# A change to a kernel

A Trainium2 kernel in raw Bass. Each change is traced through the code before it is run; then its result is given, and at the end why.

## The inputs

From the reference program:

~~~python
kernel_name = 'mk_seq_preln_d1_jaxref_r8_f59ed2'
_drawn_inputs = setup_inputs
def setup_inputs(seed: int=0):
    np.random.seed(seed)
    _w = jnp.asarray
    def _L0_attn_setup():
        import jax, jax.numpy as jnp
        import numpy as np
        NUM_HEADS = 16
        def _stablemax3_s(x):
            pos = 1.0 + x * (1.0 + 0.5 * x * (1.0 + x / 3.0))
            neg = 1.0 / (1.0 - x * (1.0 - 0.5 * x * (1.0 - x / 3.0)))
            return jnp.where(x >= 0, pos, neg)
        def stablemax3(logits, axis=-1):
            logits = logits - jnp.max(logits, axis=axis, keepdims=True)
            s = _stablemax3_s(logits)
            return s / jnp.sum(s, axis=axis, keepdims=True)
        key = jax.random.key(seed)
        k1, k2, k3 = jax.random.split(key, 3)
        B, S, D = (2, 256, 128)
        x = jax.random.normal(k1, (B, S, D), dtype=jnp.float32)
        w_qkv = jax.random.normal(k2, (3 * D, D), dtype=jnp.float32) * 0.02
        w_out = jax.random.normal(k3, (D, D), dtype=jnp.float32) * 0.02
        b_out = jnp.zeros((D,), dtype=jnp.float32)
        return {'x': x, 'w_qkv': w_qkv, 'w_out': w_out, 'b_out': b_out}
    _L0_attn_in = _L0_attn_setup()
    def _L0_ffn_setup():
        import jax, jax.numpy as jnp
        import numpy as np
        B, S, D, F, E, K = (4, 256, 128, 512, 4, 2)
        key = jax.random.key(seed)
        k = jax.random.split(key, 6)
        x = jax.random.normal(k[0], (B, S, D), jnp.float32)
        router_w = jax.random.normal(k[1], (D, E), jnp.float32) * D ** (-0.5)
        router_b = jnp.zeros((E,), jnp.float32)
        w1 = jax.random.normal(k[2], (E, D, F), jnp.float32) * 0.02
        w3 = jax.random.normal(k[3], (E, D, F), jnp.float32) * 0.02
        w2 = jax.random.normal(k[4], (E, F, D), jnp.float32) * 0.02
        return {'x': x, 'router_w': router_w, 'router_b': router_b, 'w1': w1, 'w3': w3, 'w2': w2}
    _L0_ffn_in = _L0_ffn_setup()
    _d = {'L0_attn_x': _L0_attn_in['x'], 'L0_attn_w_qkv': _L0_attn_in['w_qkv'], 'L0_attn_w_out': _L0_attn_in['w_out'], 'L0_attn_b_out': _L0_attn_in['b_out'], 'L0_ffn_router_w': _L0_ffn_in['router_w'], 'L0_ffn_router_b': _L0_ffn_in['router_b'], 'L0_ffn_w1': _L0_ffn_in['w1'], 'L0_ffn_w3': _L0_ffn_in['w3'], 'L0_ffn_w2': _L0_ffn_in['w2']}
    _x0 = _d['L0_attn_x']
    _d['L0_attn_x'] = jax.random.normal(jax.random.fold_in(jax.random.key(seed), 1), (32, 256, 128), dtype=_x0.dtype)
    del _x0
    return _d
def setup_inputs(seed=0):
    import zlib
    import numpy as np
    out = dict(_drawn_inputs(seed))
    spreads = {'L0_attn_b_out': (0.0, 0.1), 'L0_ffn_router_b': (0.0, 0.8)}
    factors = {'L0_attn_w_qkv': 8.0,
     'L0_attn_w_out': 8.0,
     'L0_ffn_router_w': 8.0,
     'L0_ffn_w1': 6.373,
     'L0_ffn_w3': 6.343,
     'L0_ffn_w2': 6.352}
    for name, (base, spread) in spreads.items():
        noise = np.random.default_rng([zlib.crc32(name.encode()), seed]).standard_normal(out[name].shape)
        drawn = base * np.exp(spread * noise) if base else spread * noise
        out[name] = jnp.asarray(drawn.astype(out[name].dtype))
    for name, factor in factors.items():
        out[name] = (out[name] * factor).astype(out[name].dtype)
    return out
~~~

## The kernel

This version passes the check below. Parts that the changes do not touch are left out, as marked.

~~~python
from contextlib import ExitStack
import numpy as np
import concourse.bass as bass
from concourse import mybir
P = 128
S = 256
D = 128
H = 16
NG = 4
E = 4
F = 512
TS = 256
PR = D + 2
F32 = mybir.dt.float32
F32R = mybir.dt.float32r
U32 = mybir.dt.uint32
I32 = mybir.dt.int32
ALU = mybir.AluOpType
ACT = mybir.ActivationFunctionType
AX = mybir.AxisListType
ROOT = 0.596071637983322
SQB = -1.5 * ROOT
QC = 2.0 / ROOT - ROOT * ROOT / 4.0
BIG23 = 8388608.0
def sizes(NB):
    return NB * S + TS, 2 * NB * S // TS + E - 1
def row_constants(NB):
    reg, nt = sizes(NB)
    parts = {
        "eoff": np.tile(np.arange(E) * reg, 4),
        "kval": np.repeat([0, 1], 16),
        "eval": np.tile(np.arange(E), 4),
# ... lines 33 to 36 left out
        "t4": np.repeat(np.arange(nt), E),
        "t256": TS * np.arange(nt),
    }
    at, n = {}, 0
# ... lines 41 to 44 left out
class Queues:
    def __init__(self, new_sem, rings):
        self.new_sem = new_sem
        self.rings = rings
        self.sems = {}
        self.value = {}
        self.count = {}
        self.q = {e: [] for e in ("sp", "pe", "act", "dve", "pool")}
    def sem_of(self, key):
        name = key[0]
        if name in self.rings:
            name = f"{name}_{key[1] % self.rings[name]}"
        if name not in self.sems:
            self.sems[name] = self.new_sem(f"s_{name}")
            self.count[name] = 0
        return name
    def put(self, eng, key, waits, fn, inc=1):
        sem = None
        if key is not None:
            sem = self.sem_of(key)
            self.count[sem] += inc
            assert key not in self.value, key
            self.value[key] = (sem, self.count[sem])
        self.q[eng].append((waits, fn, sem, inc))
    def dma(self, eng, key, waits, fn):
        self.put(eng, key, waits, fn, 16)
    def emit(self, name, eng):
# ... lines 72 to 98 left out
):
    NB = x.shape[0]
    SCALE = float(D // H) ** -0.5
    with ExitStack() as ctx:
        def sb(name, cols, dt=F32, rows=P):
            return ctx.enter_context(nc.sbuf_tensor(name, [rows, cols], dt))
        def sem(name):
            return ctx.enter_context(nc.semaphore(name))
        psum = ctx.enter_context(nc.psum_tensor("ps", [P, 4096], F32))
        UNIT = [psum[:, 1024 * i:1024 * (i + 1)] for i in range(3)]
        PO = psum[:, 3072:3584]
        PM = psum[:, 3584:4096]
        scr = nc.dram_tensor("scr_qk", [4, 2, P, 3 * S], F32, kind="Internal").ap()
        REG, NT = sizes(NB)
        NTOK = NB * S
        NP = NB // 2
        CROW, _ = row_constants(NB)
        slots = nc.dram_tensor("slots", [E * REG + TS, PR], F32, kind="Internal").ap()
        wscr = nc.dram_tensor("wscr", [E * P, 5 * F], F32, kind="Internal").ap()
        x1d = nc.dram_tensor("x1d", [NB, S, D], F32, kind="Internal").ap()
        zd = nc.dram_tensor("zd", [2 * NTOK, D], F32, kind="Internal").ap()
        scm = nc.dram_tensor("scr_m", [4, 2 * H, S], F32, kind="Internal").ap()
# ... lines 121 to 123 left out
        def cc(name):
            o, n = CROW[name]
            return crow[:, o:o + n]
# ... lines 127 to 132 left out
        X = [sb(f"X{i}", S) for i in range(8)]
        XN = [sb(f"XN{i}", S) for i in range(2)]
        XT = [sb(f"XT{i}", S) for i in range(4)]
        ST = [sb(f"ST{i}", 12) for i in range(2)]
        MV = [sb(f"MV{i}", 4) for i in range(2)]
        LR = [sb(f"LR{i}", 8) for i in range(2)]
        cst = sb("cst", 2)
        HL = [sb(f"HL{i}", 4 * S, F32R) for i in range(2)]
        KS = [sb(f"KS{i}", NG * S, F32R) for i in range(3)]
        QS = [sb(f"QS{i}", H * S, F32R) for i in range(3)]
        MN = [sb(f"MN{i}", 2 * H) for i in range(2)]
        MW = [sb(f"MW{i}", 2 * H) for i in range(2)]
        MH = [sb(f"MH{i}", 4 * H, F32R) for i in range(2)]
        MR = [sb(f"MR{i}", S, F32R, 2 * H) for i in range(2)]
        VA = [sb(f"VA{i}", 4 * 384) for i in range(2)]
        SQ = [sb(f"SQ{i}", 1024) for i in range(2)]
        T = [sb(f"T{i}", 2048) for i in range(4)]
        OS = [sb(f"OS{i}", 512) for i in range(2)]
        RC = [sb(f"RC{i}", 32) for i in range(2)]
        AT = [sb(f"AT{i}", S) for i in range(2)]
        ATT = [sb(f"ATT{i}", S) for i in range(2)]
        PL = [sb(f"PL{i}", 4 * PR) for i in range(2)]
        ST2 = [sb(f"ST2{i}", 12) for i in range(2)]
        MV2 = [sb(f"MV2{i}", 4) for i in range(2)]
        LR2 = [sb(f"LR2{i}", 8) for i in range(2)]
        X2T = [sb(f"X2T{i}", S) for i in range(2)]
        LG, RK, PS = sb("LG", 16), sb("RK", 16), sb("PS", 16)
        GT, EQ = sb("GT", 64), sb("EQ", 64)
        OH = [sb(f"OH{i}", 32) for i in range(2)]
        SEL = [sb(f"SEL{i}", 16) for i in range(2)]
        AC = sb("AC", 4 * (2 * NB + 1))
        TP, PT = sb("TP", 32), sb("PT", 32)
        LK, GE = sb("LK", 8), sb("GE", 12)
        GA = sb("GA", 4 * NB)
        IX = [sb(f"IX{i}", 8, U32) for i in range(2)]
        CN, DN, CU, DV = sb("CN", E), sb("DN", 5), sb("CU", 5), sb("DV", 4)
        FA, FL, CT, DC, VV = sb("FA", 4), sb("FL", 4), sb("CT", 20), sb("DC", 5), sb("VV", 5)
        GEQ, GP = sb("GEQ", 4 * NT), sb("GP", 4 * NT)
        BT, BU, EF = sb("BT", NT), sb("BU", NT), sb("EF", NT)
        TB = sb("TB", 2 * NT, I32)
        PX = sb("PX", 8, U32)
        PAD = sb("PAD", PR)
        WB = [sb(f"WB{i}", 5 * F, F32R) for i in range(2)]
        XG = [sb(f"XG{i}", 2 * PR) for i in range(3)]
        XH = [sb(f"XH{i}", TS, F32R) for i in range(2)]
        XL = [sb(f"XL{i}", TS, F32R) for i in range(2)]
        SI = [sb(f"SI{i}", 512) for i in range(2)]
        HH = [sb(f"HH{i}", 4 * TS) for i in range(2)]
        Y = [sb(f"Y{i}", TS) for i in range(2)]
        ZI = [sb(f"ZI{i}", 2, U32) for i in range(2)]
        Q = Queues(sem, {
            "x": 8, "qkw": 4, "kqd": 3, "kq": 3, "mrw": 4, "mrr": 4, "x1s": 8, "sc": 3, "wt": 2, "xg": 3, "z": 2,
            "fz": 3, "fx": 3, "out": 3})
        put, dma = Q.put, Q.dma
        def load(key, dst, src):
            dma("sp", key, [], lambda e: e.dma_start(dst, src))
        load(("sqs",), sqs[:, :], squares)
        load(("crow",), crow[:, :], rows[0].partition_broadcast(P))
        load(("rw",), rw[:, :], r_w)
        load(("rb",), rb[:, :], r_b.partition_broadcast(P))
        load(("wqk",), wqk[:, :], w_qk)
        load(("wv",), wv[:, :], w_v)
        load(("wo",), wo[:, :], w_o)
        load(("bo",), bo[:, :], b_o.partition_broadcast(P))
        put("dve", ("cst",), [], lambda e: [e.memset(cst[:, 0:1], -0.5), e.memset(cst[:, 1:2], -0.5)][-1])
        put("dve", ("wqs",), [("wqk",)],
            lambda e: e.tensor_scalar(wqk[:, D:], wqk[:, D:], -SCALE, None, ALU.mult))
        for i in range(3):
            put("pool", ("qzero", i), [], lambda e, i=i: e.memset(QS[i][:, :].bitcast(F32), 0.0))
            put("dve", ("kone", i), [], lambda e, i=i: e.memset(KS[i][96:P, :].bitcast(F32), 1.0))
        for i in range(2):
            put("dve", ("vzero", i), [], lambda e, i=i: e.memset(VA[i][:, :], 0.0))
            put("dve", ("vone", i), [("vzero", i)], lambda e, i=i: e.memset(
                VA[i][:, :].rearrange("p (a m c) -> p a m c", a=4, c=48)[:, :, :, 8:9], 1.0))
        Q.q["act"].append(([], lambda e: e.preload_act_table_set("natural_log_exp_and_others"), None, 0))
        def load_x(b):
            dma("sp", ("x", b), [("x1s", b - 8), ("xn2", b - 8, 1)] if b >= 8 else [], lambda e: e.dma_start(
                X[b % 8][:, :].rearrange("p (t d) -> p t d", t=2), x[b].rearrange("(t p) d -> p t d", p=P)))
        def ln_stats(b):
            st, mv, X_ = ST[b % 2], MV[b % 2], X[b % 8]
            for t in range(2):
                put("dve", ("lst", b, t), [("x", b)],
                    lambda e, t=t: e.bn_stats(st[:, 6 * t:6 * t + 6], X_[:, D * t:D * t + D]))
            for t in range(2):
                put("dve", ("lag", b, t), [("lst", b, t), ("lrs", b - 2) if b >= 2 else None],
                    lambda e, t=t: e.bn_aggr(mv[:, 2 * t:2 * t + 2], st[:, 6 * t:6 * t + 6]))
        def ln_norm(b):
# ... lines 220 to 231 left out
            put("pool", ("xb", b), [("bo",), ("xn", b, 1)],
                lambda e: e.tensor_tensor(X_[:, :].rearrange("p (t d) -> p t d", t=2),
                                          X_[:, :].rearrange("p (t d) -> p t d", t=2),
                                          bo[:, :].unsqueeze(1).to_broadcast([P, 2, D]), ALU.add))
        misc_free = [None]
        def qk(b):
            xt, hl = XT[b % 4], HL[b % 2]
            hlf = hl[:, :].bitcast(F32)
            def pe(e):
                e.matmul(PM[:, 0:S], wqk[:, 0:D], xt[:, :], start=True, stop=True)
                return e.matmul(PM[:, S:2 * S], wqk[:, D:], xt[:, :], start=True, stop=True)
            put("pe", ("qkp", b), [("xT", b), ("wqs",), misc_free[0]], pe)
            put("act", ("hi", b), [("qkp", b), ("qkw", b - 2) if b >= 2 else None],
                lambda e: e.copy(hl[:, S:3 * S], PM[:, :]))
            put("dve", ("lo", b), [("hi", b)],
                lambda e: e.tensor_tensor(
                    bass.AP(hl[:, :].tensor, 0, [[4 * S, P], [3 * S, 2], [1, S]]),
                    PM[:, :].rearrange("p (a t) -> p a t", a=2),
                    hlf[:, S:3 * S].rearrange("p (a t) -> p a t", a=2), ALU.subtract))
            misc_free[0] = ("lo", b)
        def qk_move(b):
            hl, ks, qs = HL[b % 2], KS[b % 3], QS[b % 3]
            sc = scr[b % 4]
            o, KQ = sc.offset, P * 3 * S
            def w1(e):
                return e.dma_start(bass.AP(sc.tensor, o, [[3 * S, P], [KQ + S, 2], [1, 2 * S]]),
                                   hl[:, :].bitcast(F32).rearrange("p (a c) -> p a c", a=2))
            def w2(e):
                return e.dma_start(bass.AP(sc.tensor, o + 2 * S, [[3 * S, P], [KQ - 2 * S, 2], [1, S]]),
                                   hl[:, S:3 * S].bitcast(F32).rearrange("p (a c) -> p a c", a=2))
            dma("sp", ("qkw", 2 * b), [("hi", b), ("lo", b)] + ([("kq", b - 4)] if b >= 4 else []), w1)
            dma("sp", ("qkw", 2 * b + 1), [], w2)
            w = [("qkw", 2 * b), ("qkw", 2 * b + 1), ("qzero", b % 3), ("kone", b % 3)]
            w += [("W", b - 3, 7)] if b >= 3 else []
            def rk(e):
                return e.dma_start(ks[0:96, :].bitcast(F32).rearrange("p (g t) -> p g t", g=NG),
                                   bass.AP(sc.tensor, o, [[S, 96], [32 * 3 * S, NG], [1, S]]))
            def rq(j):
                return lambda e: e.dma_start(
                    qs[24 * j:24 * j + 24, :].bitcast(F32).rearrange("p (g j s) -> p g j s", g=NG, j=4)[:, :, j, :],
                    bass.AP(sc.tensor, o + KQ + j * 24 * S, [[S, 24], [32 * 3 * S, NG], [1, S]]))
            dma("sp", ("kqd", b), w, rk)
            for j in range(4):
                dma("sp", ("kq", b) if j == 3 else ("kqd", b, j), [], rq(j))
        units = []
        def unit(key):
            n = len(units)
            units.append(key)
            return UNIT[n % 3], (units[n - 3] if n >= 3 else None)
        def S_pe(b, u):
            g, st = u // 2, u % 2
            ps, free = unit(("mn", b, u))
            ks, qs = KS[b % 3], QS[b % 3]
            def pe(e):
                for j in range(4):
                    r = e.matmul(ps[:, S * j:S * j + S],
                                 qs[0:96, (4 * g + j) * S + st * P:(4 * g + j) * S + st * P + P],
                                 ks[0:96, S * g:S * g + S], start=True, stop=True)
                return r
            put("pe", ("S", b, u), [("kqd", b, 2), ("kq", b), free], pe)
            return ps
        def S_dve(b, u, ps):
            g, st = u // 2, u % 2
            put("dve", ("mn", b, u), [("S", b, u), ("mw", b - 2) if b >= 2 else None],
                lambda e: e.tensor_reduce(MN[b % 2][:, H * st + 4 * g:H * st + 4 * g + 4],
                                          ps.rearrange("p (j t) -> p j t", j=4), AX.X, ALU.min))
        def m_split(b):
            mn, mw, mh = MN[b % 2], MW[b % 2], MH[b % 2]
            mhr = mh[:, :].rearrange("p (t c h) -> p t c h", t=2, c=2)
            put("pool", ("mw", b), [("mn", b, 7), ("mlo", b - 2) if b >= 2 else None],
                lambda e: e.tensor_scalar(mw[:, :], mn[:, :], -1.0, 1.0 + ROOT, ALU.mult, ALU.add))
            put("dve", ("mhi", b), [("mw", b), ("mT", b - 2) if b >= 2 else None],
                lambda e: e.tensor_copy(mhr[:, :, 0, :], mw[:, :].rearrange("p (t h) -> p t h", t=2)))
            put("dve", ("mlo", b), [("mhi", b)],
                lambda e: e.tensor_tensor(mhr[:, :, 1, :], mw[:, :].rearrange("p (t h) -> p t h", t=2),
                                          mhr[:, :, 0, :].bitcast(F32), ALU.subtract))
        def m_rows(b):
            mh, mr = MH[b % 2], MR[b % 2]
            def pe(e):
                for t in range(2):
                    r = e.transpose(PM[0:32, P * t:P * t + P], mh[:, 32 * t:32 * t + 32].bitcast(F32), idn)
                return r
            put("pe", ("mT", b), [("mlo", b), misc_free[0]], pe)
            put("act", ("mr", b), [("mT", b), ("mrw", b - 2) if b >= 2 else None],
                lambda e: e.copy(mr[:, :], PM[0:32, 0:S]))
            misc_free[0] = ("mr", b)
            dma("sp", ("mrw", b), [("mr", b), ("mrr", b - 4) if b >= 4 else None],
                lambda e: e.dma_start(scm[b % 4], mr[:, :].bitcast(F32)))
            dma("sp", ("mrr", b), [("mrw", b)],
                lambda e: e.dma_start(QS[b % 3][96:98, :].bitcast(F32), scm[b % 4].rearrange("(c h) s -> c (h s)", c=2)))
        def W_pe(b, u):
            g, tt = u // 2, u % 2
            ps, free = unit(("T", b, u))
            ks, qs = KS[b % 3], QS[b % 3]
            def pe(e):
                for j in range(2):
                    r = e.matmul(ps[:, 512 * j:512 * j + 512], ks[:, S * g + P * tt:S * g + P * tt + P],
                                 qs[:, (4 * g + 2 * j) * S:(4 * g + 2 * j + 2) * S], start=True, stop=True)
                return r
            put("pe", ("W", b, u), [("mrr", b), free], pe)
            return ps
        def W_act(b, u, ps):
            n = 8 * b + u
            put("act", ("sq", n), [("W", b, u), ("T", (n - 2) // 8, (n - 2) % 8) if n >= 2 else None],
                lambda e: e.activation(SQ[n % 2][:, :], ps, ACT.Square, bias=SQB))
        def W_dve(b, u, ps):
            n = 8 * b + u
            g, tt = u // 2, u % 2
            gi = 4 * b + g
            put("dve", ("T", b, u), [("sq", n), ("PV", gi - 4) if gi >= 4 else None],
                lambda e: e.scalar_tensor_tensor(T[gi % 4][:, 1024 * tt:1024 * tt + 1024], SQ[n % 2][:, :], QC, ps,
                                                 ALU.add, ALU.mult))
        def ln_(b, g):
            gi = 4 * b + g
            put("act", ("ln", gi), [("T", b, 2 * g + 1)],
                lambda e: e.activation(T[gi % 4][:, :], T[gi % 4][:, :], ACT.Ln))
        def exp_(b, g):
            gi = 4 * b + g
            put("act", ("ex", gi), [("ln", gi)],
                lambda e: e.activation(T[gi % 4][:, :], T[gi % 4][:, :], ACT.Exp, scale=-1.0))
        def vx(b, b3):
            def pe(e):
                if b is not None:
                    for t in range(2):
                        r = e.matmul(PM[:, D * t:D * t + D], XT[b % 4][:, P * t:P * t + P], wv[:, :],
                                     start=True, stop=True)
                if b3 is not None:
                    for t in range(2):
                        r = e.transpose(PM[:, S + D * t:S + D * t + D], XN[b3 % 2][:, D * t:D * t + D], idn)
                return r
            wt = [misc_free[0]]
            if b is not None:
                wt += [("xT", b), ("wv",)]
            if b3 is not None:
                wt += [("xn", b3, 1), ("sqs",)]
            it = b if b is not None else b3 - 3
            put("pe", ("vxp", it), wt, pe)
            if b is not None:
                va = VA[b % 2]
                put("act", ("v", b), [("vxp", it), ("vone", b % 2), ("PV", 4 * b - 5) if b >= 2 else None],
                    lambda e: e.copy(va[:, :].rearrange("p (a m c) -> p a m c", a=4, c=48)[:, :, :, 0:8],
                                     PM[:, 0:S].rearrange("p (a m c) -> p a m c", a=4, c=8)))
                misc_free[0] = ("v", b)
            if b3 is not None:
                put("act", ("xT", b3), [("vxp", it), ("vxp", b3 - 4) if b3 >= 4 else None],
                    lambda e: e.copy(XT[b3 % 4][:, :], PM[:, S:2 * S]))
                misc_free[0] = ("xT", b3)
        def PV(b, g):
            gi = 4 * b + g
            va, t_ = VA[b % 2], T[gi % 4]
            half, i = g // 2, g % 2
            def pe(e):
                for tt in range(2):
                    for j in range(4):
                        c = (2 * tt + half) * 384 + 96 * j + 32 * i
                        r = e.matmul(PO[32 * j:32 * j + 32, S * half:S * half + S], va[:, c:c + 32],
                                     t_[:, 1024 * tt + S * j:1024 * tt + S * j + S],
                                     start=(i == 0 and tt == 0), stop=(i == 1 and tt == 1),
                                     skip_group_check=True, tile_position=(0, 32 * j))
                return r
            put("pe", ("PV", gi), [("ex", gi), ("v", b), ("os", b - 1) if b >= 1 else None], pe)
        def o_evac(b):
            put("act", ("os", b), [("PV", 4 * b + 3), ("oT", b - 2) if b >= 2 else None],
                lambda e: e.copy(OS[b % 2][:, :], PO))
        def o_norm(b):
            def pe(e):
                for c in range(4):
                    d = 2 * (c % 2) + c // 2
                    r = e.transpose(PM[:, P * d:P * d + P], OS[b % 2][:, P * c:P * c + P], idn)
                return r
# ... lines 402 to 409 left out
        def a_T(b):
            def pe(e):
                for t in range(2):
                    r = e.transpose(PM[:, P * t:P * t + P], AT[b % 2][:, P * t:P * t + P], idn)
                return r
            put("pe", ("aT", b), [("at", b), misc_free[0]], pe)
            put("act", ("att", b), [("aT", b), ("pr", b - 2) if b >= 2 else None],
                lambda e: e.copy(ATT[b % 2][:, :], PM[:, 0:S]))
            misc_free[0] = ("att", b)
        def proj(b):
            def pe(e):
                for t in range(2):
                    r = e.matmul(PM[:, D * t:D * t + D], ATT[b % 2][:, P * t:P * t + P], wo[:, :],
                                 start=True, stop=True)
                return r
            put("pe", ("pr", b), [("att", b), ("wo",), misc_free[0]], pe)
            put("dve", ("x1", b), [("pr", b), ("xb", b)],
                lambda e: e.tensor_tensor(X[b % 8][:, :], PM[:, 0:S], X[b % 8][:, :], ALU.add))
            misc_free[0] = ("x1", b)
        def store(b):
            dma("sp", ("x1s", b), [("x1", b)],
                lambda e: e.dma_start(x1d[b].rearrange("(t p) d -> p t d", p=P),
                                      X[b % 8][:, :].rearrange("p (t d) -> p t d", t=2)))
# ... lines 433 to 445 left out
        for x_ in range(E):
            dma("sp", ("w2d", x_), [], lambda e, x_=x_: e.dma_start(
                wscr[P * x_:P * x_ + P, 4 * F:5 * F].rearrange("f (c d) -> f c d", c=4),
                w2[x_].rearrange("(c f) d -> f c d", f=P)))
        prep = [("wh", 1), ("wo2", 1)]
        prep_w = prep + [("w2d", E - 1)]
        put("dve", ("z0",), [], lambda e: e.memset(AC[:, 0:E], 0.0))
        put("dve", ("z1",), [], lambda e: e.memset(DN[:, :], 0.0))
        put("dve", ("pd0",), [], lambda e: e.memset(PAD[:, :], 0.0))
        put("dve", ("pd1",), [("pd0",)], lambda e: e.memset(PAD[:, D:D + 1], 4.0 * NTOK))
        for a in range(2):
            dma("sp", ("pad", a), [("pd1",)], lambda e, a=a: e.dma_start(
                slots[E * REG + P * a:E * REG + P * a + P, :], PAD[:, :]))
        def ln2_stats(b):
            st, mv, X_ = ST2[b % 2], MV2[b % 2], X[b % 8]
            for t in range(2):
                put("dve", ("lst2", b, t), [("x1", b)],
                    lambda e, t=t: e.bn_stats(st[:, 6 * t:6 * t + 6], X_[:, D * t:D * t + D]))
            for t in range(2):
                put("dve", ("lag2", b, t), [("lst2", b, t), ("lrs2", b - 2) if b >= 2 else None],
                    lambda e, t=t: e.bn_aggr(mv[:, 2 * t:2 * t + 2], st[:, 6 * t:6 * t + 6]))
        def ln2_norm(b):
# ... lines 468 to 473 left out
            put("pool", ("lrs2", b), [("lve2", b), ("cst",)],
                lambda e: e.tensor_tensor(lr[:, 4:6], lr[:, 0:2], cst[:, :], ALU.pow))
            sent = [("sc", p - 2, 7)] if p >= 2 else []
            for t in range(2):
                q = 2 * (b % 2) + t
                put("pool", ("xn2", b, t), [("lrs2", b), ("lnm2", b), ("x2p", b - 4) if b >= 4 else None] + sent,
                    lambda e, t=t, q=q: e.tensor_scalar(pl[:, PR * q:PR * q + D], X_[:, D * t:D * t + D],
                                                        lr[:, 2 + t:3 + t], lr[:, 4 + t:5 + t], ALU.add, ALU.mult))
                put("pool", ("tok", b, t), [("sqs",)],
                    lambda e, t=t, q=q: e.tensor_scalar(pl[:, PR * q + D:PR * q + D + 1], iot, 2.0,
                                                        2.0 * (b * S + t * P), ALU.mult, ALU.add))
        def x2T(b):
            pl, xt = PL[b // 2 % 2], X2T[b % 2]
            def pe(e):
                for t in range(2):
                    q = 2 * (b % 2) + t
                    r = e.transpose(PM[:, D * t:D * t + D], pl[:, PR * q:PR * q + D], idn)
                return r
            put("pe", ("x2p", b), [("xn2", b, 1), misc_free[0]], pe)
            put("act", ("x2T", b), [("x2p", b), ("rp", b // 2 - 1) if b >= 2 else None],
                lambda e: e.copy(xt[:, :], PM[:, 0:S]))
            misc_free[0] = ("x2T", b)
        def rt(p, name, waits, fn):
            put("dve", ("rt", p, name), [("rt", p, w) if isinstance(w, str) else w for w in waits], fn)
        def lrt(*a):
            slow["dve"].append(lambda: rt(*a))
        def lput(eng, *a):
            slow[eng].append(lambda: put(eng, *a))
        def whole(fn):
            def f(e):
                with nc.allow_low_precision(reason="whole numbers below 2^24"):
                    return fn(e)
            return f
        slow = {"dve": [], "pool": []}
        def some(eng, n):
            for _ in range(min(n, len(slow[eng]))):
                slow[eng].pop(0)()
        def before(p, name):
            return ("rt", p - 1, name) if p else None
        def router(p):
            def pe(e):
                for q in range(4):
                    r = e.matmul(PM[:, E * q:E * q + E], X2T[q // 2][:, P * (q % 2):P * (q % 2) + P],
                                 rw[:, :], start=True, stop=True)
                return r
            put("pe", ("rp", p), [("x2T", 2 * p), ("x2T", 2 * p + 1), ("rw",), misc_free[0]], pe)
            rt(p, "lg", [("rp", p), ("rb",), before(p, "lo")],
               lambda e: e.tensor_tensor(LG[:, :].rearrange("p (q e) -> p q e", e=E),
                                         PM[:, 0:16].rearrange("p (q e) -> p q e", e=E),
                                         rb[:, :].unsqueeze(1).to_broadcast([P, 4, E]), ALU.add))
            misc_free[0] = ("rt", p, "lg")
        def choices(p):
            oh, sel, pl = OH[p % 2], SEL[p % 2], PL[p % 2]
# ... lines 527 to 545 left out
            def earlier():
                for q in range(4):
                    n = 4 * p + q
                    put("pool", ("ac", n), [("rt", p, "sel"), ("z0",), ("ac", n - 1) if n else None],
                        lambda e, n=n, q=q: e.tensor_tensor(AC[:, E * n + E:E * n + 2 * E], AC[:, E * n:E * n + E],
                                                            sel[:, E * q:E * q + E], ALU.add))
            slow["dve"].append(earlier)
            lrt(p, "fe", ["oh", before(p, "lk")],
               lambda e: e.tensor_tensor(TP[:, 0:16], oh[:, 0:16], cc("eval"), ALU.mult))
            sent = [("sc", p - 2, 7)] if p >= 2 else []
            lrt(p, "e0", ["fe"] + sent,
               lambda e: e.tensor_reduce(pl[:, :].rearrange("p (q c) -> p q c", q=4)[:, :, PR - 1],
                                         TP[:, 0:16].rearrange("p (q e) -> p q e", e=E), AX.X, ALU.add))
            lrt(p, "lo", ["e0"],
# ... lines 560 to 567 left out
        def places(p):
            oh, sel, pl, ix = OH[p % 2], SEL[p % 2], PL[p % 2], IX[p % 2]
            ga = GA[:, :].rearrange("p (q k) -> p q k", k=2)[:, 4 * p:4 * p + 4, :]
            def pe(e):
                e.matmul(PM[:, 16:20], one, AC[:, 16 * p + 16:16 * p + 20], start=True, stop=True)
                e.matmul(PM[:, 0:16], one, AC[:, 16 * p:16 * p + 16], start=True, stop=False)
                return e.matmul(PM[:, 0:16], tri, sel[:, :], start=False, stop=True)
            put("pe", ("pp", p), [("ac", 4 * p + 3), ("rt", p, "sel"), misc_free[0]], pe)
            rt(p, "ps", [("pp", p), before(p, "pt")],
               lambda e: e.tensor_tensor(PS[:, :], PM[:, 0:16], cc("eoff"), ALU.add))
            rt(p, "cn", [("pp", p)],
               lambda e: e.tensor_copy(CN[:, :], PM[:, 16:20]))
            misc_free[0] = ("rt", p, "cn")
            lrt(p, "pt", ["ps", before(p, "sm")],
               lambda e: e.tensor_tensor(PT[:, :].rearrange("p (k a) -> p k a", k=2),
                                         oh[:, :].rearrange("p (k a) -> p k a", k=2),
                                         PS[:, :].unsqueeze(1).to_broadcast([P, 2, 16]), ALU.mult))
            sent = [("sc", p - 2, 7)] if p >= 2 else []
            lrt(p, "sm", ["pt"] + sent,
               whole(lambda e: e.tensor_reduce(ix[:, :], PT[:, :].rearrange("p (a e) -> p a e", e=E),
                                               AX.X, ALU.add)))
            def send():
                for i in range(8):
                    k, q = i // 4, i % 4
                    lput("pool", ("sc", p, i), [("rt", p, "sm"), ("rt", p, "e0"), ("tok", 2 * p + 1, 1)],
                         lambda e, k=k, q=q: e.indirect_dma_start(
                             out=slots[:, :], in_=pl[:, PR * q:PR * q + PR], in_offset=None,
                             out_offset=bass.IndirectOffsetOnAxis(ap=ix[:, 4 * k + q:4 * k + q + 1], axis=0)), 16)
            slow["dve"].append(send)
# ... lines 597 to 600 left out
        def schedule(s, p, t0, n, last):
            def st(name, waits, fn):
                put("dve", ("sd", s, name), [("sd", s, w) if isinstance(w, str) else w for w in waits], fn)
            prev = ("sd", s - 1, "dn") if s else ("z1",)
            st("fa", [("rt", p, "cn"), prev],
               lambda e: e.tensor_scalar(FA[:, :], CN[:, :], 1.0 / TS, (0.5 if last else -0.5) * (TS - 1) / TS,
                                         ALU.mult, ALU.add))
            st("fb", ["fa"], lambda e: e.tensor_scalar(FL[:, :], FA[:, :], BIG23, BIG23, ALU.add, ALU.subtract))
            st("av", ["fb"], lambda e: e.tensor_tensor(FA[:, :], FL[:, :], DN[:, 0:4], ALU.subtract))
            st("ct", ["av", ("crow",)],
               lambda e: e.tensor_tensor(CT[:, :].rearrange("p (a c) -> p a c", c=4),
                                         FA[:, :].unsqueeze(1).to_broadcast([P, 5, 4]),
                                         cc("tri5").rearrange("p (a c) -> p a c", c=4), ALU.mult))
            st("cu", ["ct"], lambda e: e.tensor_reduce(CU[:, :], CT[:, :].rearrange("p (a c) -> p a c", c=4),
                                                       AX.X, ALU.add))
            st("cm", ["cu"], lambda e: e.tensor_scalar(CU[:, :], CU[:, :], float(n), None, ALU.min))
            st("dc", ["cm"], lambda e: e.tensor_tensor(DC[:, :], DN[:, :], CU[:, :], ALU.subtract))
            st("vv", ["dc"], lambda e: e.scalar_tensor_tensor(VV[:, :], DC[:, :], float(TS), cc("reg5"),
                                                              ALU.mult, ALU.add))
            st("dv", ["vv"], lambda e: e.tensor_tensor(DV[:, :], VV[:, 1:5], VV[:, 0:4], ALU.subtract))
            ge = GEQ[:, 0:4 * n].rearrange("p (t c) -> p t c", c=4)
            gp = GP[:, 0:4 * n].rearrange("p (t c) -> p t c", c=4)
            st("ge", ["cm"],
               lambda e: e.tensor_tensor(ge, CU[:, 1:5].unsqueeze(1).to_broadcast([P, n, 4]),
                                         cc("t4")[:, 0:4 * n].rearrange("p (t c) -> p t c", c=4), ALU.is_le))
            st("gp", ["ge", "dv"],
               lambda e: e.tensor_tensor(gp, ge, DV[:, :].unsqueeze(1).to_broadcast([P, n, 4]), ALU.mult))
            st("bt", ["gp"], lambda e: e.tensor_reduce(BT[:, 0:n], gp, AX.X, ALU.add))
            st("bu", ["bt", "vv"],
               lambda e: e.scalar_tensor_tensor(BU[:, 0:n], BT[:, 0:n], VV[:, 0:1], cc("t256")[:, 0:n],
                                                ALU.add, ALU.add))
            st("base", ["bu"],
               lambda e: e.tensor_scalar(TB[:, t0:t0 + n], BU[:, 0:n], float(E * REG), None, ALU.min))
            st("ef", ["ge"], lambda e: e.tensor_reduce(EF[:, t0:t0 + n], ge, AX.X, ALU.add))
            st("wb", ["ef"],
               lambda e: e.tensor_scalar(TB[:, NT + t0:NT + t0 + n], EF[:, t0:t0 + n], float(E - 1), float(P),
                                         ALU.min, ALU.mult))
            st("dd", ["dc"], lambda e: e.tensor_tensor(DN[:, 0:4], DC[:, 0:4], CU[:, 1:5], ALU.add))
            put("dve", ("sd", s, "dn"), [("sd", s, "dd"), ("sd", s, "wb"), ("sd", s, "base")],
                lambda e: e.memset(DN[:, 4:5], 0.0))
        def pads(p):
            put("dve", ("px",), [("rt", p, "cn"), ("crow",), ("sqs",)],
                lambda e: e.scalar_tensor_tensor(PX[:, :].rearrange("p (a e) -> p a e", a=2),
                                                 CN[:, :].unsqueeze(1).to_broadcast([P, 2, 4]), iot,
                                                 cc("pad8").rearrange("p (a e) -> p a e", a=2), ALU.add, ALU.add))
            for i in range(8):
                dma("pool", ("pw", i), [("px",), ("pd1",)],
                    lambda e, i=i: e.indirect_dma_start(
                        out=slots[:, :], out_offset=bass.IndirectOffsetOnAxis(ap=PX[:, i:i + 1], axis=0),
                        in_=PAD[:, :], in_offset=None))
        def tile_load(k, s, filled):
            wb, xg = WB[k % 2], XG[k % 3]
            def ldx(e):
                v = e.value_load(TB[0:1, k:k + 1], min_val=0, max_val=E * REG)
                return e.dma_start(xg[:, :].rearrange("p (a c) -> p a c", a=2),
                                   slots[bass.ds(v, TS), :].rearrange("(a p) c -> p a c", p=P))
            def ldw(e):
                v = e.value_load(TB[0:1, NT + k:NT + k + 1], min_val=0, max_val=(E - 1) * P)
                return e.dma_start(wb[:, :].bitcast(F32), wscr[bass.ds(v, P), :])
            dma("sp", ("wt", k), [("sd", s, "dn"), ("yp", k - 2) if k >= 2 else None] + prep_w, ldw)
            dma("sp", ("xg", k), [("zi", k - 3) if k >= 3 else None, ("pad", 1)] + filled, ldx)
        def tile_T(k):
            xg, xh, xl = XG[k % 3], XH[k % 2], XL[k % 2]
            def pe(e):
                for a in range(2):
                    r = e.transpose(PM[:, P * a:P * a + P], xg[:, PR * a:PR * a + D], idn)
                return r
            put("pe", ("gT", k), [("xg", k), misc_free[0]], pe)
            put("act", ("xh", k), [("gT", k), ("hp", k - 2, 1) if k >= 2 else None],
                lambda e: e.copy(xh[:, :], PM[:, 0:TS]))
            put("dve", ("xl", k), [("xh", k)],
                lambda e: e.tensor_tensor(xl[:, :], PM[:, 0:TS], xh[:, :].bitcast(F32), ALU.subtract))
            misc_free[0] = ("xl", k)
            put("dve", ("zi", k), [("xg", k), ("z", k - 2, 1) if k >= 2 else None],
                lambda e: e.scalar_tensor_tensor(
                    ZI[k % 2][:, :], xg[:, :].rearrange("p (a c) -> p a c", a=2)[:, :, PR - 1], EF[:, k:k + 1],
                    xg[:, :].rearrange("p (a c) -> p a c", a=2)[:, :, D], ALU.not_equal, ALU.add))
        def tile_h(k, half):
            ps, free = unit(("hh", k, half))
            wb, xh, xl, n = WB[k % 2], XH[k % 2], XL[k % 2], 2 * k + half
            def pe(e):
                for m in range(2):
                    for c in range(2):
                        o = ps[:, 512 * m + TS * c:512 * m + TS * c + TS]
                        col = 2 * F * m + P * (2 * half + c)
                        wh, wl = wb[:, col:col + P], wb[:, col + F:col + F + P]
                        e.matmul(o, wh, xh[:, :], start=True, stop=False, skip_group_check=True)
                        e.matmul(o, wh, xl[:, :], start=False, stop=False, skip_group_check=True)
                        r = e.matmul(o, wl, xh[:, :], start=False, stop=True, skip_group_check=True)
                return r
            put("pe", ("hp", k, half), [("xh", k), ("xl", k), ("wt", k), free], pe)
            put("act", ("si", n), [("hp", k, half), ("hh", (n - 2) // 2, n % 2) if n >= 2 else None],
                lambda e: e.activation(SI[n % 2][:, :], ps[:, 0:512], ACT.Silu))
            put("dve", ("hh", k, half), [("si", n), ("yp", k - 2) if k >= 2 else None],
                lambda e: e.tensor_tensor(HH[k % 2][:, 512 * half:512 * half + 512], SI[n % 2][:, :], ps[:, 512:1024],
                                          ALU.mult))
        def tile_y(k):
            wb, h = WB[k % 2], HH[k % 2]
            def pe(e):
                for a in range(2):
                    for c in range(4):
                        r = e.matmul(PM[:, D * a:D * a + D], h[:, TS * c + P * a:TS * c + P * a + P],
                                     wb[:, 4 * F + D * c:4 * F + D * c + D].bitcast(F32),
                                     start=(c == 0), stop=(c == 3), skip_group_check=True)
                return r
            put("pe", ("yp", k), [("hh", k, 0), ("hh", k, 1), misc_free[0]], pe)
            put("dve", ("y", k), [("yp", k)] + ([("z", k - 2, 1)] if k >= 2 else []),
                lambda e: e.tensor_copy(Y[k % 2][:, :], PM[:, 0:TS]))
            misc_free[0] = ("y", k)
            for a in range(2):
                dma("pool", ("z", k, a), [("y", k), ("zi", k)],
                    lambda e, a=a: e.indirect_dma_start(
                        out=zd[:, :], out_offset=bass.IndirectOffsetOnAxis(ap=ZI[k % 2][:, a:a + 1], axis=0),
                        in_=Y[k % 2][:, D * a:D * a + D], in_offset=None,
                        bounds_check=2 * NTOK - 1, oob_is_err=False))
        def combine(c, zs):
            zb = T[c % 3][:, :]
            xb = (SQ[0][:, :], SQ[1][:, :], T[3][:, 0:1024])[c % 3]
            w = [("out", c - 3)] if c >= 3 else [("PV", 4 * NB - 1)]
            dma("sp", ("fx", c), w + [("x1s", b) for b in range(4 * c, 4 * c + 4)],
                lambda e: e.dma_start(xb.rearrange("p (q d) -> p q d", q=8),
                                      x1d[4 * c:4 * c + 4].rearrange("b (t p) d -> p (b t) d", p=P)))
            dma("sp", ("fz", c), zs,
                lambda e: e.dma_start(zb.rearrange("p (q d) -> p q d", q=8),
                                      zd[8 * P * 2 * c:8 * P * 2 * (c + 1), :].rearrange("(q p k) d -> p q (k d)", p=P, k=2)))
            for k in range(2):
                for q in range(8):
                    g = 2 * (8 * c + q) + k
                    put("dve", ("fo", c, k, q), [("fz", c), ("fx", c), ("fo", c, 0, q) if k else None],
                        lambda e, k=k, q=q, g=g: e.scalar_tensor_tensor(
                            xb[:, D * q:D * q + D], zb[:, 2 * D * q + D * k:2 * D * q + D * k + D], GA[:, g:g + 1],
                            xb[:, D * q:D * q + D], ALU.mult, ALU.add))
            dma("sp", ("out", c), [("fo", c, 1, 7)],
                lambda e: e.dma_start(out[4 * c:4 * c + 4].rearrange("b (t p) d -> p (b t) d", p=P),
                                      xb.rearrange("p (q d) -> p q d", q=8)))
        LEAD = 14
        for i in range(-4, NB + 5):
            for k in range(8):
                has = lambda b: 0 <= b < NB
                n = 8 * i + k + LEAD
                sbt, su = n // 8, n % 8
# ... lines 742 to 773 left out
                    a_T(i - 1)
                if k == 7 and has(i - 1):
                    proj(i - 1)
                    store(i - 1)
                if k % 2 == 0:
                    pb, pg = (i, k // 2 - 2) if k >= 4 else (i - 1, k // 2 + 2)
                    if has(pb):
                        PV(pb, pg)
                if k % 2 == 0 and has(i if k >= 2 else i - 1):
                    ln_(*((i, k // 2 - 1) if k >= 2 else (i - 1, 3)))
                if k % 2 == 1 and has(i if k >= 3 else i - 1):
                    exp_(*((i, k // 2 - 1) if k >= 3 else (i - 1, 3)))
                if has(sbt):
                    S_dve(sbt, su, sps)
                if k == 6 and has(i + 4):
                    ln_stats(i + 4)
                    ln_norm(i + 4)
                if k == 0 and has(i - 2):
                    ln2_stats(i - 2)
                    ln2_norm(i - 2)
                if k == 2 and has(i + 1):
                    m_split(i + 1)
                if k == 3 and has(i - 1):
                    o_evac(i - 1)
        some("dve", 99)
        some("pool", 99)
        Q.q["act"].append(([], lambda e: e.preload_act_table_set("silu_and_others"), None, 0))
        pads(NP - 1)
        schedule(0, NP - 1, 0, NT, True)
        filled = [("sc", p, 7) for p in range(max(0, NP - 3), NP)] + [("pw", 7)]
        for k in range(NT + 2):
            if k < NT:
                tile_load(k, 0, filled)
            if 1 <= k <= NT:
                tile_T(k - 1)
                tile_h(k - 1, 0)
            if k >= 2:
                tile_y(k - 2)
            if 1 <= k <= NT:
                tile_h(k - 1, 1)
        zs = [("z", k, a) for k in range(NT - 2, NT) for a in (1,)]
        for c in range(NB // 4):
            combine(c, zs)
        Q.q["sp"].append(([("out", c) for c in range(max(0, NB // 4 - 3), NB // 4)], lambda e: e.nop(), None, 0))
        with nc.Block() as block:
            @block.sync
            def _(e):
                Q.emit("sp", e)
            @block.tensor
            def _(e):
                Q.emit("pe", e)
            @block.scalar
            def _(e):
                Q.emit("act", e)
            @block.vector
            def _(e):
                Q.emit("dve", e)
            @block.gpsimd
            def _(e):
                Q.emit("pool", e)
_OUTS = [((32, 256, 128), "float32")]
def kernel(**inputs):
    import numpy as _np
    import concourse.bacc as _bacc
    from concourse import mybir as _mybir
    from concourse.bass_utils import run_bass_kernel_spmd as _run
    x = _np.ascontiguousarray(inputs["L0_attn_x"])
    wqkv = _np.asarray(inputs["L0_attn_w_qkv"])
    perm = _np.arange(128).reshape(2, 2, 4, 8).transpose(0, 2, 1, 3).reshape(-1)
    k = _np.arange(128)
# ... lines 844 to 857 left out
    }
    nc = _bacc.Bacc("TRN2", target_bir_lowering=False, num_devices=1)
    arrays, args = {}, []
    for name, a in feeds.items():
        a = _np.ascontiguousarray(a)
        arrays[f"in_{name}_dram"] = a
        args.append(nc.dram_tensor(f"in_{name}_dram", a.shape, _mybir.dt.from_np(a.dtype), kind="ExternalInput").ap())
    for i, (shape, dtype) in enumerate(_OUTS):
        dt = _mybir.dt.from_np(_np.dtype(dtype))
        args.append(nc.dram_tensor(f"out_{i}_dram", (x.shape[0],) + shape[1:], dt, kind="ExternalOutput").ap())
# ... lines 868 to 872 left out
~~~

## The check

Each version is built for the chip and then run in the instruction-level simulator with its race detector on. The run must end, and the outputs must be finite and agree with the reference within bounds. A version can fail by a data race, a semaphore race, a deadlock, NaN or inf, wrong values, a read of memory that it has not written, or a refusal by the build. The simulator fills memory that was never written with NaN and refuses most reads of bytes that still belong to an earlier tile.

## Change 1, to the kernel above

~~~diff
--- before.py
+++ after.py
@@ -172,8 +172,8 @@
         TB = sb("TB", 2 * NT, I32)
         PX = sb("PX", 8, U32)
         PAD = sb("PAD", PR)
-        WB = [sb(f"WB{i}", 5 * F, F32R) for i in range(2)]
-        XG = [sb(f"XG{i}", 2 * PR) for i in range(3)]
+        WB = [QS[i][:, 0:5 * F] for i in range(3)]
+        XG = [sb(f"XG{i}", 2 * PR) for i in range(5)]
         XH = [sb(f"XH{i}", TS, F32R) for i in range(2)]
         XL = [sb(f"XL{i}", TS, F32R) for i in range(2)]
         SI = [sb(f"SI{i}", 512) for i in range(2)]
@@ -181,7 +181,7 @@
         Y = [sb(f"Y{i}", TS) for i in range(2)]
         ZI = [sb(f"ZI{i}", 2, U32) for i in range(2)]
         Q = Queues(sem, {
-            "x": 8, "qkw": 4, "kqd": 3, "kq": 3, "mrw": 4, "mrr": 4, "x1s": 8, "sc": 3, "wt": 2, "xg": 3, "z": 2,
+            "x": 8, "qkw": 4, "kqd": 3, "kq": 3, "mrw": 4, "mrr": 4, "x1s": 8, "sc": 3, "wt": 3, "xg": 5, "z": 2,
             "fz": 3, "fx": 3, "out": 3})
         put, dma = Q.put, Q.dma
         def load(key, dst, src):
@@ -648,8 +648,8 @@
                     lambda e, i=i: e.indirect_dma_start(
                         out=slots[:, :], out_offset=bass.IndirectOffsetOnAxis(ap=PX[:, i:i + 1], axis=0),
                         in_=PAD[:, :], in_offset=None))
-        def tile_load(k, s, filled):
-            wb, xg = WB[k % 2], XG[k % 3]
+        def tile_load(k, s, filled, w):
+            wb, xg = WB[k % 3], XG[k % 5]
             def ldx(e):
                 v = e.value_load(TB[0:1, k:k + 1], min_val=0, max_val=E * REG)
                 return e.dma_start(xg[:, :].rearrange("p (a c) -> p a c", a=2),
@@ -657,10 +657,12 @@
             def ldw(e):
                 v = e.value_load(TB[0:1, NT + k:NT + k + 1], min_val=0, max_val=(E - 1) * P)
                 return e.dma_start(wb[:, :].bitcast(F32), wscr[bass.ds(v, P), :])
-            dma("sp", ("wt", k), [("sd", s, "dn"), ("yp", k - 2) if k >= 2 else None] + prep_w, ldw)
-            dma("sp", ("xg", k), [("zi", k - 3) if k >= 3 else None, ("pad", 1)] + filled, ldx)
+            if w:
+                dma("sp", ("wt", k), [("sd", s, "dn"), ("yp", k - 3) if k >= 3 else ("W", NB - 1, 7)] + prep_w, ldw)
+            else:
+                dma("sp", ("xg", k), [("zi", k - 5) if k >= 5 else None, ("gT", k - 5) if k >= 5 else None, ("pad", 1), ("sd", s, "dn")] + filled, ldx)
         def tile_T(k):
-            xg, xh, xl = XG[k % 3], XH[k % 2], XL[k % 2]
+            xg, xh, xl = XG[k % 5], XH[k % 2], XL[k % 2]
             def pe(e):
                 for a in range(2):
                     r = e.transpose(PM[:, P * a:P * a + P], xg[:, PR * a:PR * a + D], idn)
@@ -671,13 +673,9 @@
             put("dve", ("xl", k), [("xh", k)],
                 lambda e: e.tensor_tensor(xl[:, :], PM[:, 0:TS], xh[:, :].bitcast(F32), ALU.subtract))
             misc_free[0] = ("xl", k)
-            put("dve", ("zi", k), [("xg", k), ("z", k - 2, 1) if k >= 2 else None],
-                lambda e: e.scalar_tensor_tensor(
-                    ZI[k % 2][:, :], xg[:, :].rearrange("p (a c) -> p a c", a=2)[:, :, PR - 1], EF[:, k:k + 1],
-                    xg[:, :].rearrange("p (a c) -> p a c", a=2)[:, :, D], ALU.not_equal, ALU.add))
         def tile_h(k, half):
             ps, free = unit(("hh", k, half))
-            wb, xh, xl, n = WB[k % 2], XH[k % 2], XL[k % 2], 2 * k + half
+            wb, xh, xl, n = WB[k % 3], XH[k % 2], XL[k % 2], 2 * k + half
             def pe(e):
                 for m in range(2):
                     for c in range(2):
@@ -695,18 +693,21 @@
                 lambda e: e.tensor_tensor(HH[k % 2][:, 512 * half:512 * half + 512], SI[n % 2][:, :], ps[:, 512:1024],
                                           ALU.mult))
         def tile_y(k):
-            wb, h = WB[k % 2], HH[k % 2]
+            wb, h = WB[k % 3], HH[k % 2]
             def pe(e):
                 for a in range(2):
                     for c in range(4):
-                        r = e.matmul(PM[:, D * a:D * a + D], h[:, TS * c + P * a:TS * c + P * a + P],
+                        r = e.matmul(PO[:, D * a:D * a + D], h[:, TS * c + P * a:TS * c + P * a + P],
                                      wb[:, 4 * F + D * c:4 * F + D * c + D].bitcast(F32),
                                      start=(c == 0), stop=(c == 3), skip_group_check=True)
                 return r
-            put("pe", ("yp", k), [("hh", k, 0), ("hh", k, 1), misc_free[0]], pe)
+            put("pe", ("yp", k), [("hh", k, 0), ("hh", k, 1), ("y", k - 1) if k else ("os", NB - 1)], pe)
+            put("dve", ("zi", k), [("xg", k), ("sd", 0, "dn"), ("z", k - 2, 1) if k >= 2 else None],
+                lambda e: e.scalar_tensor_tensor(
+                    ZI[k % 2][:, :], XG[k % 5][:, :].rearrange("p (a c) -> p a c", a=2)[:, :, PR - 1], EF[:, k:k + 1],
+                    XG[k % 5][:, :].rearrange("p (a c) -> p a c", a=2)[:, :, D], ALU.not_equal, ALU.add))
             put("dve", ("y", k), [("yp", k)] + ([("z", k - 2, 1)] if k >= 2 else []),
-                lambda e: e.tensor_copy(Y[k % 2][:, :], PM[:, 0:TS]))
-            misc_free[0] = ("y", k)
+                lambda e: e.tensor_copy(Y[k % 2][:, :], PO[:, 0:TS]))
             for a in range(2):
                 dma("pool", ("z", k, a), [("y", k), ("zi", k)],
                     lambda e, a=a: e.indirect_dma_start(
@@ -801,16 +802,24 @@
         pads(NP - 1)
         schedule(0, NP - 1, 0, NT, True)
         filled = [("sc", p, 7) for p in range(max(0, NP - 3), NP)] + [("pw", 7)]
-        for k in range(NT + 2):
+        for k in range(3):
+            tile_load(k, 0, filled, False)
+        for k in range(3):
+            tile_load(k, 0, filled, True)
+        tile_T(0)
+        for k in range(NT + 1):
             if k < NT:
-                tile_load(k, 0, filled)
-            if 1 <= k <= NT:
-                tile_T(k - 1)
-                tile_h(k - 1, 0)
-            if k >= 2:
-                tile_y(k - 2)
-            if 1 <= k <= NT:
-                tile_h(k - 1, 1)
+                tile_h(k, 0)
+            if k + 3 < NT:
+                tile_load(k + 3, 0, filled, False)
+            if k + 1 < NT:
+                tile_T(k + 1)
+            if k < NT:
+                tile_h(k, 1)
+            if k:
+                tile_y(k - 1)
+                if k + 2 < NT:
+                    tile_load(k + 2, 0, filled, True)
         zs = [("z", k, a) for k in range(NT - 2, NT) for a in (1,)]
         for c in range(NB // 4):
             combine(c, zs)
~~~

### Trace

1. Hunks, in order.
 - `WB` becomes three views `QS[i][:, 0:5 * F]`, 2560 of 4096 F32R columns. `XG` goes from 3 to 5 slots.
 - The rings become `"wt": 3, "xg": 5`.
 - `tile_load` is split by a flag `w` into a weight half and a token half, with new waits.
 - `tile_T` uses `XG[k % 5]` and loses `zi`. `tile_h` uses `WB[k % 3]`.
 - `tile_y` writes `PO` (columns 3072:3584, bank 6) instead of `PM` (bank 7), holds `zi`, and no longer sets `misc_free`.
 - The main loop loads three tiles ahead and transposes one tile ahead.

2. Space and operands. `WB` frees 2*2560 columns and `XG` adds 2*260, so the allocation shrinks. `WB[i]` is now an access pattern instead of a tensor. Its uses include `wb[:, :].bitcast(F32)` and `wb[:, col:col + P]`, and a slice of `QS` is already bitcast in `rq`. Rows span 128 partitions and `wscr[bass.ds(v, P), :]` has 2560 columns, so the shapes match. The largest `wb` column is 4F+512 = 2560, inside the view.

3. Are the attention reads and writes of `QS` finished before `wt` 0, 1 and 2 land? With NB=32, those three wait on `("W", 31, 7)`. `W_pe` and `S_pe` are the printed PE readers of `QS`, and W(31,7) is the last of the W keys. The Trainium skill states that MATMULs start and complete in program order, so W(31,7) covers all three slots. S(31,u) must precede the minima, `mrr` 31 and therefore W(31). DMA writers: `mrr` is waited on by W, and the `kq`/`kqd` writes are waited on by S at the counts of `("kqd", b, 2)` and `("kq", b)`. `("kqd", b, 2)` is the fourth increment of that block on its ring semaphore, so it covers all four. The pool `qzero` memset comes before those DMAs. This closes.

4. Is any other user of the name `WB` present before the tile phase? Printed uses are only `tile_load`, `tile_h` and `tile_y`. Lines 433 to 445, where the weight preparation behind `("wh", 1)` and `("wo2", 1)` is issued, are left out. If they staged through `WB`, they would now touch `QS` while it is in use. The printed lines neither show nor exclude that, so it stays a residual risk.

5. Weight slots afterwards. `wt` 3 goes to slot 0 and waits on yp0. PE program order puts hp(0,0) and hp(0,1) before yp0, so all slot-0 readers are done. It is issued at k=1 by `tile_load(k + 2, 0, filled, True)`, after `tile_y(0)`. The middle trip k=30 issues wt32 after yp29, and 32-3=29 agrees. NT = 64+3 = 67; the last is at k=64, wt66. Trips 1 to 64 issue wt3 to wt66, and the prologue wt0 to wt2, so none is missing or doubled.

6. Token slots. The prologue issues xg0 to xg2, and k=0 to 63 issue xg3 to xg66. xg5 (slot 0, at k=2) waits on `zi` 0 and `gT` 0. `zi` and the PE transpose are the only readers of `XG`, and each now has its own wait. The earlier code let `zi` stand for both; is the added `gT` enough? gT0 is on PE at the prologue, and `zi` 0 is in `tile_y(0)` at k=1, so both keys precede xg5.

7. `TB` and `EF`. Token loads now precede weight loads on SP, so `value_load(TB...)` for xg0 would lose its order against the schedule. The added `("sd", s, "dn")` restores it, since `dn` waits on `base` and `wb`. `zi` reads `EF[:, k:k+1]` and adds `("sd", 0, "dn")`; `wb` waits on `ef`, so the column is written. The slots data stays covered by `filled` and `("pad", 1)`.

8. Semaphores. xg k and xg k+5 share one. Its waiters on value k are gT k and zi k, both of which xg k+5 waits for. wt k and wt k+3 share one; the waiters are hp(k,·), ahead of yp k. No two in-flight loads share a count, which the Trainium skill warns against.

9. `PO`. yp0 waits on `("os", 31)`, the final ACT read of bank 6, itself after PV(31,3). yp k waits on y(k-1), the DVE read. Engine overlap on the bank is excluded. Within the bank, group a=0 closes with `stop` before a=1 starts with `start`. The skill says `first_mm` clears bits and not data, so the finished columns stand.

10. `PM`. gT(k+1) waits on `misc_free` = xl(k). xl(k) waits on xh(k), so both readers of bank 7 are done. Since yp left this bank, nothing else in the loop needs `misc_free`. For gT0 it is whatever the router phase left, as set by `cn` or a later printed assignment.

11. `XH`/`XL`/`HH`/`SI`. xh(k+1), issued at trip k, waits on hp(k-1,1), which PE received at trip k-1. xl follows xh, so `XL` inherits that wait. hh(k,half) waits on yp(k-2), issued at trip k-1. si(n) waits on hh of n-2. The third-unit ring gives hp(k,0) the wait hh(k-2,1) and hp(k,1) the wait hh(k-1,0). For the first trips the units are the last attention units, released by `T` entries.

12. Could the new order lock? Trip k on PE: hp(k,0), gT(k+1), hp(k,1), yp(k-1). DVE: hh(k,0), xl(k+1), hh(k,1), zi(k-1), y(k-1). ACT: si(2k), xh(k+1), si(2k+1). SP: xg(k+3), wt(k+2).
 - gT(k+1) needs xg(k+1), on SP at trip k-2. That xg waits on zi(k-4), put on DVE at trip k-3.
 - hp(k,0) needs wt(k), on SP at trip k-2 behind yp(k-3), also trip k-2.
 - xg(k+3) needs zi(k-2), trip k-1. zi(k-1) needs z(k-3,1), whose y(k-3) was put at trip k-2.
 - yp(k-1) needs hh(k-1,1) and y(k-2), both trip k-1.
 Every wait points backwards. At k=67 only yp66, zi66, y66 and its scatters remain.

13. Outputs. `Y[k % 2]` and `ZI[k % 2]` are rewritten after `("z", k-2, 1)`, whose ring count includes scatter 0. `tile_y` still issues both scatters for all 67 tiles, so `zs` still covers z65 and z66 before `combine`. `combine` uses `T` and `SQ`, not `QS`, so the weight alias does not meet it.

14. Weighing. No fault follows from printed lines. The riskiest new access is the `wt` 0 to 2 write into `QS`, closed by `("W", NB - 1, 7)` with PE completion order. The next is the `TB` read by xg0, closed by the added `("sd", s, "dn")`. What remains is the unseen weight preparation; if it used `WB`, a race would come first. The forecast is a pass.

Verdict before the run: it passes the check (chance of passing: 77 in 100).

### Result

The version passed the check.

## Why change 1 passed

A near version deadlocked:

~~~text
DeadlockException: Deadlock detected!
simulate(): machine quiescent with 11 timeline(s) still parked — deadlock:
  Core 0: DVE waits for PL, PL waits for DVE.
  Core 0: DVE is stuck at I-15232 (TensorScalarPtr, kernel.py:677): s_z_0 (Sem230) is 0 and must be >= 32. PL I-17655 (DMACopy, kernel.py:713) would add 16, but comes 2 instructions after I-17652, where PL is stuck; 67 more instructions would add to it.
  Core 0: PL is stuck at I-17652 (EventSemaphore, just before kernel.py:713): s_y (Sem229) is 0 and must be >= 1. DVE I-15236 (TensorCopy, kernel.py:710) would add 1, but comes 2 instructions after I-15232, where DVE is stuck; 66 more instructions would add to it.
[cut]
~~~

From that version to this one:

~~~diff
--- before.py
+++ after.py
@@ -674,8 +674,4 @@
                 lambda e: e.tensor_tensor(xl[:, :], PM[:, 0:TS], xh[:, :].bitcast(F32), ALU.subtract))
             misc_free[0] = ("xl", k)
-            put("dve", ("zi", k), [("xg", k), ("z", k - 2, 1) if k >= 2 else None],
-                lambda e: e.scalar_tensor_tensor(
-                    ZI[k % 2][:, :], xg[:, :].rearrange("p (a c) -> p a c", a=2)[:, :, PR - 1], EF[:, k:k + 1],
-                    xg[:, :].rearrange("p (a c) -> p a c", a=2)[:, :, D], ALU.not_equal, ALU.add))
         def tile_h(k, half):
             ps, free = unit(("hh", k, half))
@@ -707,4 +703,8 @@
                 return r
             put("pe", ("yp", k), [("hh", k, 0), ("hh", k, 1), ("y", k - 1) if k else ("os", NB - 1)], pe)
+            put("dve", ("zi", k), [("xg", k), ("sd", 0, "dn"), ("z", k - 2, 1) if k >= 2 else None],
+                lambda e: e.scalar_tensor_tensor(
+                    ZI[k % 2][:, :], XG[k % 5][:, :].rearrange("p (a c) -> p a c", a=2)[:, :, PR - 1], EF[:, k:k + 1],
+                    XG[k % 5][:, :].rearrange("p (a c) -> p a c", a=2)[:, :, D], ALU.not_equal, ALU.add))
             put("dve", ("y", k), [("yp", k)] + ([("z", k - 2, 1)] if k >= 2 else []),
                 lambda e: e.tensor_copy(Y[k % 2][:, :], PO[:, 0:TS]))
~~~

The easiest place to break was the DVE queue once the transpose runs one tile ahead. Trip k now calls `tile_T(k + 1)` before `tile_y(k - 1)`. `zi` k waits on `("z", k - 2, 1)`, and that scatter waits on `("y", k - 2)`.

In the near version `zi` stood in `tile_T`. At trip 1, DVE then held `zi` 2, `hh` (1,1), `y` 0, in that order. `zi` 2 needs both tile-0 scatters, 32 on `s_z_0`. The first of them needs `y` 0, queued behind `zi` 2. The message shows this pair: DVE is stuck at I-15232 on `s_z_0` ≥ 32, and I-15236, two instructions later, would raise `s_y`; Pool waits for `s_y` ≥ 1 at I-17652.

The passing version puts `("zi", k)` inside `tile_y(k)`, just before `("y", k)`. `zi` 2 then comes at trip 3, after `y` 0 at trip 1. The rule comes from the code and message: an in-order queue may not hold a wait ahead of the instruction that the wait depends on.

`XG` slots are also released by `("gT", k - 5)`, a wait that the diff between the two versions leaves unchanged. `zi` k reads `XG[k % 5]`, which stays held because `xg` k + 5 waits on `zi` k.

The trace in hindsight. The forecast was right. Step 12 decided it: it places `zi(k-1)` after `y(k-3)` from two trips earlier, which is the order that the near version lacked. No step that decides the verdict is false; the "three tiles ahead" of step 1 holds for the token loads only, as the loop loads weights for `k + 2`. The recount agrees: NT = 67, `xg` 3 to 66 in trips 0 to 63, `wt` 3 to 66 in trips 1 to 64. Step 14 ranked the `QS` alias as riskiest and did not single out the placement of `zi`, though step 12 had closed it. Step 4 rested on left-out lines; the pass settles its doubt for the simulated run, with no race on `QS` reported. The chip was not run.

To carry over. When a software-pipelined loop moves one stage a tile ahead, list each in-order queue for the first trips and check that every instruction's wait is met by something already queued ahead, including chains that pass through another engine's DMA.
